# A change to a kernel

A Trainium2 kernel in Tile. Each change is traced through the code before it is run; then its result is given, and at the end why.

## The inputs

From the reference program:

~~~python
kernel_name = 'mk_gnn_preln_d1_gnn_r8_e6f850'
def setup_inputs(seed: int=0):
    np.random.seed(seed)
    _w = jnp.asarray
    def _rec_inputs():
        import jax
        import jax.numpy as jnp
        _gk = jax.random.key(seed)
        x = -0.000202 + 1 * jax.random.normal(jax.random.fold_in(_gk, 1), (12500, 128), jnp.float32)
        _s = jax.random.randint(jax.random.fold_in(_gk, 2), (200000,), 0, 12500, jnp.int32)
        _d = jax.random.randint(jax.random.fold_in(_gk, 3), (200000,), 0, 12500, jnp.int32)
        _loop = jnp.arange(12500, dtype=jnp.int32)
        src = jnp.concatenate([_s, _d, _loop])
        dst = jnp.concatenate([_d, _s, _loop])
        _o = jnp.argsort(dst, stable=True)
        src = src[_o]
        dst = dst[_o]
        edge_attr_20 = -8.62073e-06 + 0.999901 * jax.random.normal(jax.random.fold_in(_gk, 12), (412500, 20), jnp.float32)
        edge_weight = jax.random.uniform(jax.random.fold_in(_gk, 13), (412500,), jnp.float32, 0.0, 0.999999)
        return (x, src, dst, edge_attr_20, edge_weight)
    x, src, dst, edge_attr_20, edge_weight = _rec_inputs()
    def _L0_gnn_setup():
        import jax, jax.numpy as jnp
        import numpy as np
        N_ATOMS = 6250
        N_EDGES = 200000
        N_ATOM_BASIS = 128
        N_RBF = 20
        N_FILTERS = 128
        LOG2 = 0.6931471805599453
        def ssp(x):
            return jax.nn.softplus(x) - LOG2
        key = jax.random.key(seed)
        ks = jax.random.split(key, 16)
        x = jax.random.normal(ks[0], (N_ATOMS, N_ATOM_BASIS), dtype=jnp.float32)
        f_ij = jax.random.normal(ks[1], (N_EDGES, N_RBF), dtype=jnp.float32)
        rcut_ij = jax.random.uniform(ks[2], (N_EDGES,), dtype=jnp.float32)
        idx_i = jnp.sort(jax.random.randint(ks[3], (N_EDGES,), 0, N_ATOMS))
        idx_j = jax.random.randint(ks[4], (N_EDGES,), 0, N_ATOMS)
        s = lambda fi: 1.0 / np.sqrt(fi)
        W_in2f = jax.random.normal(ks[5], (N_ATOM_BASIS, N_FILTERS), dtype=jnp.float32) * s(N_ATOM_BASIS)
        W_f1 = jax.random.normal(ks[6], (N_RBF, N_FILTERS), dtype=jnp.float32) * s(N_RBF)
        b_f1 = jnp.zeros((N_FILTERS,), dtype=jnp.float32)
        W_f2 = jax.random.normal(ks[7], (N_FILTERS, N_FILTERS), dtype=jnp.float32) * s(N_FILTERS)
        b_f2 = jnp.zeros((N_FILTERS,), dtype=jnp.float32)
        W_o1 = jax.random.normal(ks[8], (N_FILTERS, N_ATOM_BASIS), dtype=jnp.float32) * s(N_FILTERS)
        b_o1 = jnp.zeros((N_ATOM_BASIS,), dtype=jnp.float32)
        W_o2 = jax.random.normal(ks[9], (N_ATOM_BASIS, N_ATOM_BASIS), dtype=jnp.float32) * s(N_ATOM_BASIS)
        b_o2 = jnp.zeros((N_ATOM_BASIS,), dtype=jnp.float32)
        return {'x': x, 'f_ij': f_ij, 'rcut_ij': rcut_ij, 'idx_i': idx_i, 'idx_j': idx_j, 'W_in2f': W_in2f, 'W_f1': W_f1, 'b_f1': b_f1, 'W_f2': W_f2, 'b_f2': b_f2, 'W_o1': W_o1, 'b_o1': b_o1, 'W_o2': W_o2, 'b_o2': b_o2}
    _L0_gnn_all = _L0_gnn_setup()
    _L0_gnn_in = {k: v for k, v in _L0_gnn_all.items() if k in ('W_in2f', 'W_f1', 'b_f1', 'W_f2', 'b_f2', 'W_o1', 'b_o1', 'W_o2', 'b_o2')}
    del _L0_gnn_all
    return {'x': x, 'src': src, 'dst': dst, 'edge_attr_20': edge_attr_20, 'edge_weight': edge_weight, 'L0_gnn_W_in2f': _L0_gnn_in['W_in2f'], 'L0_gnn_W_f1': _L0_gnn_in['W_f1'], 'L0_gnn_b_f1': _L0_gnn_in['b_f1'], 'L0_gnn_W_f2': _L0_gnn_in['W_f2'], 'L0_gnn_b_f2': _L0_gnn_in['b_f2'], 'L0_gnn_W_o1': _L0_gnn_in['W_o1'], 'L0_gnn_b_o1': _L0_gnn_in['b_o1'], 'L0_gnn_W_o2': _L0_gnn_in['W_o2'], 'L0_gnn_b_o2': _L0_gnn_in['b_o2']}
~~~

## The kernel

This version passes the check below. Parts that the changes do not touch are left out, as marked.

~~~python
import math
from contextlib import ExitStack
import concourse.bass as bass
import concourse.tile as tile
from concourse import mybir
from concourse.ap import dram_disjoint_views
from concourse.masks import make_identity
from concourse._compat import with_exitstack
F32 = mybir.dt.float32
BF16 = mybir.dt.bfloat16
F16 = mybir.dt.float16
I32 = mybir.dt.int32
AF = mybir.ActivationFunctionType
ALU = mybir.AluOpType
PSUM = bass.MemoryType.PSUM
P = 128
TG = 16
CH = 512
NCHUNK = TG * P // CH
QT = CH // P
SEGS = (59,39,30,27,19,14,8,8)
RW = P + 1
# ... lines 23 to 27 left out
UT = 7
# ... lines 29 to 33 left out
HQ = 7
PV = 120
WIN = PV * QT
SORTED = (6, 11, 16, 21, 25, 30, 35, 39, 43, 47, 51, 55, 60, 64, 69, 73, 78, 82, 87, 91, 96, 101, 105, 110, 115, 119, 124, 130, 135, 140, 145, 150)
# ... lines 38 to 42 left out
def sequence(n_edges):
    permuted = SORTED
    n = NPG + ceil_div(n_edges - NPG * NCHUNK * WIN, NCHUNK * CH)
    off, size = [], []
# ... lines 47 to 80 left out
):
    nc = tc.nc
    N, D = x.shape
    NGA, _, RBF, _ = f_t.shape
    permuted, NG, off, size = sequence(n_edges)
# ... lines 86 to 89 left out
    SUMT = ceil_div(N + P, P)
    parts = next(n for n in range(3, SUMT + 1) if SUMT % n == 0)
# ... lines 92 to 98 left out
    class Segment:
# ... lines 100 to 143 left out
        def read(self, b):
# ... lines 145 to 151 left out
    QN = QT * P
    NQ = ceil_div(N, QN)
    NC = NG * NCHUNK
    NPART = ceil_div(NC, P)
# ... lines 156 to 175 left out
    after = sbuf("after", [P, P], F16)
    rest_of = sbuf("rest_of", [P, P], F16)
    turn = sbuf("turn", [P, NCHUNK, QT])
    places = sbuf("places", [P, P])
# ... lines 180 to 191 left out
    segs = [Segment(k) for k in range(len(SEGS))]
# ... lines 193 to 199 left out
    ln = ctx.enter_context(tc.tile_pool(name="ln", bufs=2))
# ... lines 201 to 257 left out
    def ranges(psum):
        ends = ln.tile([P, 2, NPART], F32, name="ends", bufs=1)
# ... lines 260 to 269 left out
        nc.vector.tensor_reduce(worst, ends, axis=mybir.AxisListType.XY, op=ALU.max)
        nbad = psum.tile([P, QT, P], F32, name="nbad", tag="acc")[:1, 0, :1]
        nc.tensor.matmul(nbad, worst, ones, start=True, stop=True)
        nc.vector.tensor_copy(bad[:, NFLAG - 3:NFLAG - 2], nbad)
    def constants():
        early[0] = load_x(0)
# ... lines 276 to 289 left out
        nc.gpsimd.iota(places, pattern=[[1, P]], base=0, channel_multiplier=0,
                       allow_small_or_imprecise_dtypes=True)
# ... lines 292 to 306 left out
        nc.vector.scalar_tensor_tensor(after, ident, BIG, after, op0=ALU.mult, op1=ALU.add)
# ... lines 308 to 310 left out
    def permute_constants():
# ... lines 312 to 330 left out
        at = ln.tile([P, 1], F32, name="row_at", bufs=1)
# ... lines 332 to 337 left out
        ind = ln.tile([P, 5], F32, name="ind", bufs=1)
        nc.vector.tensor_scalar(ind, places[:, RBF:RBF + 5], at, None, op0=ALU.is_equal)
        for T in sels:
            edge_t = T * P
            half_t = edge_t / 2
            for t, (e0, e1, c) in enumerate(((1.0, 0.0, -edge_t), (0.5, 0.5, -half_t - 1.0),
# ... lines 344 to 347 left out
                w = ln.tile([P, 2], F32, name="sel_w", bufs=1)
# ... lines 349 to 359 left out
    def late_biases(psum):
        nc.vector.tensor_scalar(nbo1, bo1, -1.0, None, op0=ALU.mult)
        b12 = psum.tile([P, QT, P], F32, name="b12_out", tag="acc")[:, 0, :]
        nc.tensor.matmul(b12, bo1.to_broadcast([P, P]), wo2, start=True, stop=True)
        nc.vector.tensor_add(bo2, b12, bo2)
    early = {}
    quads = []
    def make_h(q, psum, halves=False):
        n = min(QT, NTILE - q * QT)
        xb = early.pop(q, None)
        if xb is None:
            xb = load_x(q)
            for _ in range(6 if halves else 3):
                yield
        st = ln.tile([P, QT, 6], F32, name="st")
        mv = ln.tile([P, QT, 2], F32, name="mv")
# ... lines 376 to 378 left out
        if halves:
            yield
        rs = ln.tile([P, QT], F32, name="rs")
# ... lines 382 to 384 left out
        ve = ln.tile([P, QT], F32, name="ve")
        nc.vector.tensor_scalar(ve[:, :n], mv[:, :n, 1], EPS, -0.5, op0=ALU.add, op1=ALU.mult)
        r2 = ln.tile([P, QT], F32, name="r2")
# ... lines 388 to 395 left out
        if halves:
            yield
        xps = psum.tile([P, QT, P], F32, name="xps", tag="acc")
        for i in range(n):
            nc.tensor.transpose(xps[:, i, :], xb[:, i, :], ident)
        if halves:
            yield
        xT = ln.tile([P, QT, P], F32, name="xT")
        nc.scalar.activation(xT[:, :n, :], xps[:, :n, :], AF.Relu)
        yield
        hps = psum.tile([P, QT, P], F32, name="hps", tag="acc")
        for i in range(n):
            nc.tensor.matmul(hps[:, i, :], xT[:, i, :], win, start=True, stop=True)
        if halves:
            yield
        left = ln.tile([P, QT, P], F32, name="left")
        nc.scalar.activation(left[:, :n, :], hps[:, :n, :], AF.Copy)
        hb = ln.tile([P, QT, 3, P], BF16, name="hb")
        nc.scalar.activation(hb[:, :n, 0, :], left[:, :n, :], AF.Copy)
        yield
        nc.vector.tensor_sub(left[:, :n, :], left[:, :n, :], hb[:, :n, 0, :])
        if halves:
            yield
        nc.scalar.activation(hb[:, :n, 1, :], left[:, :n, :], AF.Copy)
        yield
        nc.vector.tensor_sub(hb[:, :n, 2, :], left[:, :n, :], hb[:, :n, 1, :])
        for (b, rows), table in zip(tables, h3_t):
# ... lines 423 to 431 left out
            if q == NQ - 1:
# ... lines 433 to 449 left out
    def x_pieces(t0, n):
# ... lines 451 to 454 left out
        if full:
            pieces.append((P, slice(0, full), slice(n0, n0 + full * P)))
        if rest:
            pieces.append((rest, slice(full, n), slice(n0 + full * P, N)))
# ... lines 459 to 466 left out
    def finish(t0, n, sT, quad, psum, z, xo=None, bank=("v", 3)):
        pieces = x_pieces(t0, n)
        if xo is None:
# ... lines 470 to 480 left out
        v = psum.tile([P, QT, P], F32, name="v_out", tag=bank[0], bufs=bank[1])
# ... lines 482 to 490 left out
    def anyway(edge, quad, psum):
        before = edge.tile([P, P], F32, name="before", bufs=1)
# ... lines 493 to 495 left out
        none = edge.tile([P, SUMT // parts * P], F32, name="none", bufs=1)
        nc.vector.memset(none, 0.0)
        rows = sums[:, :].rearrange("(p a c) f -> a p (c f)", p=P, a=parts)
        for a in range(parts):
            nc.sync.dma_start(rows[a], none)
        with tc.For_i(0, NGA, 1) as g:
# ... lines 502 to 505 left out
            ends = []
            for name, t in (("src", src_t), ("dst", dst_t)):
                e = edge.tile([P, TG], I32, name=name)
                nc.sync.dma_start(e, t[:, bass.ds(g * TG, TG)])
                ends.append(e)
# ... lines 511 to 513 left out
            nc.vector.tensor_copy(src, ends[0])
            a = edge.tile([P, NCHUNK, CH], F32, name="a")
            r = edge.tile([P, NCHUNK, CH], F32, name="r")
            for c in range(NCHUNK):
                z = psum.tile([P, 2, CH], F32, name="z")[:, 0, :]
# ... lines 519 to 522 left out
            count = edge.tile([P, TG], F32, name="count")
            other = edge.tile([P, TG], F32, name="other")
            row = edge.tile([P, TG], I32, name="row")
            for t in range(TG):
                c, i = divmod(t, QT)
                nodes = psum.tile([P, P], F32, name="nodes")
                nc.tensor.transpose(nodes, src[:, t:t + 1].to_broadcast([P, P]), ident)
                same = quad.tile([P, P], F32, name="same")
# ... lines 531 to 533 left out
                nc.vector.scalar_tensor_tensor(mark, nodes, src[:, t:t + 1], before,
                                               op0=ALU.is_equal, op1=ALU.mult,
                                               accum_out=count[:, t:t + 1])
# ... lines 537 to 539 left out
                nc.vector.scalar_tensor_tensor(other[:, one], count[:, one], 0.0, other[:, one],
# ... lines 541 to 543 left out
                nc.gpsimd.indirect_dma_start(
                    out=near.rearrange("p k f -> p (k f)"), out_offset=None, in_=h3[:, :],
                    in_offset=bass.IndirectOffsetOnAxis(ap=ends[1][:, one], axis=0))
                v = psum.tile([P, P], F32, name="v", bufs=3)
# ... lines 548 to 554 left out
                acc = psum.tile([P, P], F32, name="acc")
                nc.tensor.matmul(acc, same, m, start=True, stop=True)
                o = quad.tile([P, P], F32, name="o")
                nc.scalar.activation(o, acc, AF.Copy)
# ... lines 559 to 561 left out
        for t0 in range(0, NTILE, QT):
# ... lines 563 to 565 left out
            tps = psum.tile([P, QT, P], F32, name="t_out", tag="nodes")
# ... lines 567 to 569 left out
            nc.scalar.activation(sT[:, :n, :], tps[:, :n, :], AF.Copy)
            z = psum.tile([P, 2, CH], F32, name="z_out", tag="z")[:, 0, :]
            for _ in finish(t0, n, sT[:, :n, :].rearrange("p c f -> p (c f)"), quad, psum, z):
                pass
    with tc.tile_pool(name="edge", bufs=2) as edge, tc.tile_pool(
        name="quad", bufs=3
    ) as quad, tc.tile_pool(name="psum", bufs=1, space=PSUM) as psum, tc.tile_pool(name="state_ps", bufs=1, space=PSUM) as state_ps:
        NB = 2
        SB = 8
        kept = {}
# ... lines 580 to 587 stand in the diff
                half = seg.tiles(b) * P // 2
                v = seg.views[VIEWS][seg.row(b):seg.row(e), :].rearrange(
                    "(r c) f -> r (c f)", c=half)
                for q in range(0, 2 * (e - b), P):
                    n = min(P, 2 * (e - b) - q)
                    for r in range(low, half - low, ZN * ZR):
                        w = min(ZN * ZR, half - low - r)
                        todo.append((
                            v[q:q + n, r * RW:(r + w) * RW].rearrange("r (k f) -> r k f", f=ZR * RW),
                            zero[:n, None, :].to_broadcast([n, w // ZR, ZR * RW]),
                            int(b != seg.b0)))
            full = (NBLK - 1) // BG * BG
            for b, e in ((0, seg.b0), (seg.b0, min(seg.b1, full)), (seg.b1, full)):
                if b < e:
                    put(b, e, seg.low)
            for b in range(full, NBLK):
# ... lines 604 to 606 left out
                for r in range(2):
                    r0 = seg.row(b) + r * half + low
                    todo.append((seg.views[VIEWS][r0:r0 + n * ZR, :]
                                 .rearrange("(q c) f -> q (c f)", c=ZR), zero[:n, :], 1))
            return todo
        class Group:
            def __init__(self, g):
                self.g = g
                self.seg = next(s for s in segs if s.g0 * NCHUNK <= g * NCHUNK < s.c1)
# ... lines 616 to 624 left out
                i = g - self.seg.g0
# ... lines 626 to 637 left out
                if g not in permuted:
# ... lines 639 to 654 left out
            def columns(self):
                if len(self.cols) == 3:
                    w, src_i, _ = self.cols
                    part = edge.tile([P, SB * TG], I32, name="part", bufs=1)
                    nc.vector.tensor_scalar(part[:, :w], src_i[:, :w], 7, None,
                                            op0=ALU.logical_shift_right)
                    blk = edge.tile([P, SB * TG], F32, name="blk")
                    nc.vector.tensor_copy(blk[:, :w], part[:, :w])
# ... lines 663 to 689 left out
            def hidden(self, c):
                z = psum.tile([P, 2, CH], F32, name="z")
# ... lines 692 to 696 left out
            def hidden_exp(self, c):
# ... lines 698 to 705 left out
            def blocks(self, c):
                inb = quad.tile([P, QT, NBLK], F16, name="inb", bufs=4)
                nc.vector.tensor_tensor(
                    inb, count_ps[:, None, :NBLK].to_broadcast([P, QT, NBLK]),
# ... lines 710 to 712 left out
            def rank(self, c):
# ... lines 714 to 716 left out
                    self.slot = edge.tile([P, TG], I32, name="slot", bufs=4)
# ... lines 718 to 720 left out
                for i, at in enumerate(seg.cleared):
# ... lines 722 to 724 left out
                    if i == 0:
                        self.limit(6 * len(segs), ALU.is_gt, seg.low, used[:, :, :seg.b1])
                    else:
                        self.limit(6 * len(segs) + 1, ALU.is_gt, seg.low,
                                   used[:, :, seg.b1:NBLK - 1])
                        self.limit(6 * len(segs) + 2, ALU.is_gt, seg.low_last,
# ... lines 731 to 734 left out
            def rank_end(self, c):
# ... lines 736 to 738 left out
                if self.g * NCHUNK + c == seg.c1 - 1:
                    self.pass_on()
                    i = 6 * segs.index(seg)
# ... lines 742 to 773 left out
                at = quad.tile([WP, CH], BF16, name="at")
# ... lines 775 to 777 left out
            def bias(self, c):
                v = psum.tile([P, QT, P], F32, name="v", bufs=3)
# ... lines 780 to 783 left out
                else:
                    nc.scalar.activation(v, spread(bf2, QT), AF.Copy)
# ... lines 786 to 797 left out
            def picked(self, c, ps):
                hg = quad.tile([P, QT, P], F32, name="hg", bufs=2)
                for i in range(QT):
                    j = c * QT + i
                    nc.scalar.activation(hg[:, i, :], ps[:, i, :], AF.Copy,
                                         scale=self.rcut[:, j:j + 1])
                return hg
            def message(self, c, v, hg):
                if c % 2 == 0:
                    kept["o"] = quad.tile([P, 2 * QT, RW], F32, name="o", bufs=4)
# ... lines 808 to 812 left out
                for i in range(QT):
                    j = c * QT + i
                    put = nc.gpsimd.indirect_dma_start(
# ... lines 816 to 822 left out
                    for names in due:
                        for name in names:
                            tc.add_manual_dep(
                                put.ins, name,
# ... lines 827 to 829 left out
        apart = segs[0].c1
        def quad_room():
            return quad.tile([P, QT, P], F32, name="xo", bufs=6).rearrange("p c f -> p (c f)")
        class Permuted(Group):
# ... lines 834 to 836 left out
            def rows(self, c):
# ... lines 838 to 841 left out
                if c % 2 == 0:
                    self.near_p = quad_room().bitcast(BF16)
# ... lines 844 to 847 left out
            def columns(self):
                pass
            def hidden(self, c):
                z = psum.tile([P, 2, CH], F32, name="z")
                ev = self.from_.ev[c // 2]
                for k in range(2):
                    for q in range(3):
                        nc.tensor.matmul(z[:, k, :], w1s[:, q, :], ev[:3 * WR, k, :],
# ... lines 856 to 860 left out
            def blocks(self, c):
                if c < NCHUNK - 1:
                    return
                for h in range(2):
# ... lines 865 to 867 left out
                    inb = quad.tile([P, QT, NBLK], F16, name="inb", bufs=4)
                    nc.vector.tensor_tensor(
                        inb, count_ps[:, None, :NBLK].to_broadcast([P, QT, NBLK]),
# ... lines 871 to 879 left out
            def rank_end(self, c):
# ... lines 881 to 895 left out
                if h and self.g == seg.here[-1] and seg is not sorts[-1]:
# ... lines 897 to 904 left out
            def window(self, c):
                self.at_w = self.from_.ev[c // 2][3 * WR:, c % 2, :]
# ... lines 907 to 914 left out
            def picked(self, c, ps):
                hg = quad.tile([P, QT, P], F32, name="hg", bufs=2)
                s = self.from_.scalars
                for i in range(QT):
                    j = c * QT + i
                    nc.scalar.activation(hg[:, i, :], ps[:, i, :], AF.Copy, scale=s[:, j, 0:1])
                return hg
            def message(self, c, v, hg):
                if c % 2 == 0:
                    kept["o"] = quad.tile([P, 2 * QT, RW], F32, name="o", bufs=4)
# ... lines 925 to 938 left out
                statics.append((fix[w * FIXED:(w + 1) * FIXED, :].rearrange("(t p) f -> p t f", p=P),
                                o[:, 2:, :]))
        statics = []
        class Permute:
            def __init__(self, g):
                self.g = g
                i = permuted.index(g)
# ... lines 946 to 973 stand in the diff
                if self.early:
                    a0 = rows_at + 5 * NC + 8 + self.w0 // NCHUNK % 2 * (256 + 2 * QB)
                    assert a0 + 256 + 2 * QB <= NTILE * P
                    col = early_room[:, a0:a0 + 256]
                    self.inb_room = early_room[:, a0 + 256:a0 + 256 + 2 * QB].bitcast(F16)
                else:
                    col = ln.tile([P, QT, P], F32, name="col", tag="left", bufs=2)
                    col = col.rearrange("p c f -> p (c f)")
                    self.inb_room = ln.tile([P, QT, 3, P], BF16, name="inb_r", tag="hb", bufs=2)
                    self.inb_room = self.inb_room.rearrange("p c k f -> p (c k f)").bitcast(F16)
# ... lines 984 to 986 left out
                self.part, self.inside = at(36).bitcast(I32), at(52).bitcast(I32)
                self.pc = at(68, 4 * TG).rearrange("p (t i) -> p t i", i=4)
                self.rel, self.blk, self.top, self.s, self.pos, self.diff = (
                    at(132 + i * TG) for i in range(6))
                self.o = at(132 + 6 * TG, TG // 2).bitcast(F16)
# ... lines 992 to 998 stand in the diff
                    t = t.rearrange("p c f -> p (c f)")
                self.slabs[c] = t
                nc.sync.dma_start(t.rearrange("p (j k i) -> p j k i", j=QT, k=4)[:, :, 0, :],
                                  p_f[self.w0 + c])
            def columns(self):
# ... lines 1004 to 1006 left out
                nc.vector.tensor_scalar(self.part, src, 7, None, op0=ALU.logical_shift_right)
                nc.vector.tensor_scalar(self.inside, src, P - 1, None, op0=ALU.bitwise_and)
                pc = self.pc
                nc.vector.tensor_copy(self.blk, self.part)
# ... lines 1011 to 1025 left out
            def blocks(self, j):
                if j < 3:
                    inb = self.inb_room[:, j * QB:(j + 1) * QB].rearrange("p (t b) -> p t b", b=NBLK)
                else:
                    inb = quad.tile([P, QT, NBLK], F16, name="inb", bufs=4)
                nc.vector.tensor_tensor(
                    inb, count_ps[:, None, :NBLK].to_broadcast([P, NCHUNK, NBLK]),
# ... lines 1033 to 1035 left out
            def count(self, j):
                self.acc = self.bank()[:, :QB]
                for i in range(j):
                    nc.tensor.matmul(self.acc, every, self.inb[i], start=i == 0, stop=False)
                nc.tensor.matmul(self.acc, after, self.inb[j], start=j == 0, stop=True)
            def top_of(self, j):
                nc.vector.tensor_reduce(self.top[:, j * NCHUNK:(j + 1) * NCHUNK],
                                        self.acc.rearrange("p (t b) -> p t b", b=NBLK),
                                        axis=mybir.AxisListType.X, op=ALU.max)
            def static(self):
# ... lines 1046 to 1048 left out
            def prefix(self):
                self.acc = self.bank()[:, :TG]
                nc.tensor.matmul(self.acc, after, self.o, start=True, stop=False,
                                 skip_group_check=True)
                for d in range(1, QT):
                    nc.tensor.matmul(self.acc[:, d * NCHUNK:], every, self.o[:, :TG - d * NCHUNK],
                                     start=False, stop=d == QT - 1, skip_group_check=True)
            def position(self):
                shift_by = float(CH - FIXED)
                nc.vector.scalar_tensor_tensor(self.diff, self.acc, -BIG - shift_by, self.s,
                                               op0=ALU.add, op1=ALU.subtract)
                nc.vector.tensor_tensor(most_over, most_over, self.acc, op=ALU.max)
# ... lines 1061 to 1063 left out
            def prepare(self, c):
                slab = self.slabs[c].rearrange("p (j k i) -> p j k i", j=QT, k=4)
# ... lines 1066 to 1068 left out
                nc.vector.tensor_copy(
                    slab[:, :, 0, RBF + 1:RBF + 5],
                    self.pc.rearrange("p (j c) i -> p j c i", c=NCHUNK)[:, :, c, :])
                for k in range(2):
                    nc.vector.tensor_sub(slab[:, :, k + 1, :], slab[:, :, k, :], top[:, :, k, :, 1])
                nc.vector.tensor_tensor(slab[:, :, 3, :],
                                        places[:, None, :WR].to_broadcast([P, QT, WR]),
                                        of_c(self.rel)[:, :, None].to_broadcast([P, QT, WR]),
                                        op=ALU.is_equal)
# ... lines 1078 to 1084 stand in the diff
                                            op0=ALU.is_equal)
# ... lines 1086 to 1099 stand in the diff
                    w, i = divmod(j, QT)
                    nc.tensor.matmul(self.acc[:, j, :],
                                     self.ev[w // 2][:3 * WR, w % 2, i * P:(i + 1) * P],
                                     sels[self.seg.T][:, w % 2 * 2 + i if i < 2 else 0, :],
                                     start=True, stop=True)
            def read(self):
                self.scalars = edge.tile([P, TG, 4], F32, name="scalars")
                nc.scalar.activation(self.scalars, self.acc, AF.Copy)
        permutes = {g: Permute(g) for g in permuted}
        def sorting(k, phase):
            for g, p in permutes.items():
                for f in p.plan.get((k - g * NCHUNK, phase), ()):
                    f()
        def all_moved():
# ... lines 1114 to 1128 stand in the diff
                    T = seg.read(b)
                    n = next(n for n in range(self.size, 0, -1)
                             if n == 1 or n * T <= UT and b % self.size % n == 0
                             and b % self.size + n <= self.size
                             and b + n <= NBLK and seg.read(b + n - 1) == T)
                    k = ceil_div(T, UT)
# ... lines 1135 to 1137 left out
                self.m, self.to, self.acc, self.done = {}, {}, {}, []
                self.banks = [("acc", 1)]
            def load(self, u):
                if u >= len(self.units):
# ... lines 1142 to 1148 stand in the diff
                        m[:, :nb * n, :].rearrange("p (b t) f -> p b (t f)", b=nb),
                        self.seg.table[r:r + nb * T * P, :]
                        .rearrange("(b p t) f -> p b t f", p=P, t=T)[:, :, t0:t0 + n, :]
                        .rearrange("p b t f -> p b (t f)"))
                n = max(n, 0)
                if n < nt:
                    assert nb == 1
# ... lines 1156 to 1161 left out
            def compare(self, u):
                b0, nb, t0, nt = self.units[u]
                n = nb * nt
                to = edge.tile([P, UT, P], F32, name="to", bufs=4)
                k = max(0, min(nt, self.seg.tiles(b0) - t0)) * nb
                for p, a, e in ((P, 0, k), (self.seg.kw, k, n)):
                    if a < e:
                        nc.vector.tensor_tensor(
                            to[:p, a:e, :], count_ps[:p, None, :].to_broadcast([p, e - a, P]),
                            self.m[u][:p, a:e, P:].to_broadcast([p, e - a, P]), op=ALU.is_equal)
                self.to[u] = to
            def add(self, u):
                b0, nb, t0, nt = self.units[u]
                m, to = self.m.pop(u), self.to.pop(u)
                for j in range(nb * nt):
# ... lines 1177 to 1189 stand in the diff
                    p = P if t < self.seg.tiles(b) else self.seg.kw
                    nc.tensor.matmul(self.acc[b // self.size][:, i, :], m[:p, j, :P], to[:p, j, :],
                                     start=t == 0, stop=t == self.seg.read(b) - 1)
                    if t == self.seg.read(b) - 1 and (i == self.size - 1 or b == NBLK - 1):
                        self.done.append(b)
                        owed.append(self)
            def ends(self, u):
                b0, nb, t0, nt = self.units[u]
                b = b0 + nb - 1
                return t0 + nt == self.seg.read(b) and (b % self.size == self.size - 1 or b == NBLK - 1)
            def keep(self):
                for b in self.done:
                    b0 = b // self.size * self.size
                    acc = self.acc.pop(b // self.size)
# ... lines 1204 to 1206 left out
                    if self.seg is segs[0]:
                        nc.scalar.activation(sums_b, acc[:, :b + 1 - b0, :], AF.Copy)
                    else:
                        nc.vector.tensor_add(sums_b, sums_b, acc[:, :b + 1 - b0, :])
                self.done = []
        groups = {}
        LG, LW, LR, LZ = 10, 6, 6, 4
        def of(k):
            return groups[k // NCHUNK], k % NCHUNK
# ... lines 1216 to 1222 stand in the diff
                make(*of(j))
                made[name] = j
        def pairs(make):
            return lambda g, c: None if c % 2 else make(g, c)
        def rows(g, c):
            g.rows(c)
        def blocks(g, c):
            if c == 0:
                g.columns()
            g.blocks(c)
        def hidden(g, c):
            g.hidden(c)
        def hidden_exp(g, c):
            g.hidden_exp(c)
# ... lines 1237 to 1251 left out
        def step(k, units=(), aside=()):
            def has(j):
                return 0 <= j < NCH
            group((k + LG) // NCHUNK)
            part("rows", min(k + LW, 2 * k + 3, NEXT if k < NEXT - 3 else NCH), rows)
# ... lines 1257 to 1268 stand in the diff
            if k == permuted[-1] * NCHUNK:
                all_moved()
            if has(k + 1):
                g, c = of(k + 1)
# ... lines 1273 to 1276 left out
            if has(k + 2):
                g, c = of(k + 2)
                ps[k + 2] = psum.tile([P, QT, P], F32, name="picked", tag="v", bufs=3)
                g.pick(c, ats.pop(k + 2), ps[k + 2])
                if k + 2 > 0:
                    bs[k + 2] = g.bias(c)
            part("window", k + 3, window)
            for c in owed:
# ... lines 1285 to 1296 stand in the diff
            part("blocks", min(k + LR + 1, 2 * k + 3), blocks)
            for r in tops:
# ... lines 1299 to 1306 stand in the diff
            for r in ready[:-1]:
                for _ in r:
                    pass
            for r in ready[-1:]:
                next(r, None)
                tops.append(r)
            sorting(k, "ready")
            for c, u in units:
                c.load(u + AHEAD)
        zeros = {}
        units = {}
        collects = [Collect(seg) for seg in segs]
        AHEAD = 3
        clears = [(seg, d) for seg in segs for d in clear(seg)]
        jobs = [(segs[0], 0), *((seg, 1) for seg in segs)]
        due = [seg.cleared[i] - 12 + 2 * (seg is not segs[0]) for seg, i in jobs]
        todo = [sum(seg is s and (d[2] == i or s is not segs[0]) for s, d in clears)
                for seg, i in jobs]
        t0, i = 0, 0
        while i < len(jobs):
            j = max(range(i, len(jobs)), key=lambda j: sum(todo[i:j + 1]) / (due[j] - t0))
            n = sum(todo[i:j + 1])
            for m in range(n):
                zeros.setdefault(t0 + m * (due[j] - t0) // n, []).append(clears.pop(0))
            t0, i = due[j], j + 1
        at = [seg.c1 + 9 for seg in segs[:-1]]
        work = [sum(seg.read(b) for b in range(NBLK)) for seg in segs[:-1]]
# ... lines 1334 to 1343 left out
        for i, c in enumerate(collects[:-1]):
            for u, (_, nb, _, nt) in enumerate(c.units):
                pos = max(pos, at[i])
                todo.append((int(pos), c, u))
                pos += nb * nt / rate[i]
        i, k = 0, todo[0][0]
        while i < len(todo):
            ends = 0
            units[k] = []
            while i < len(todo) and todo[i][0] <= k and len(units[k]) < 2:
                _, c, u = todo[i]
# ... lines 1355 to 1361 stand in the diff
            pending = []
            for q, xo in homes:
                n = min(QT, NTILE - q * QT)
# ... lines 1365 to 1367 left out
                pending.append((xo, pieces))
# ... lines 1369 to 1379 left out
        XK = (permuted[-1] + 2) * NCHUNK
        assert XK < NCH - 50
        def early_homes():
            for q in range(NX):
                if q < 6:
                    yield q, quad.tile([P, QT, P], F32, name="xo", bufs=6)
                elif q < 12:
                    yield q, ln.tile([P, QT, P], F32, name="xo", tag=("xb", "xT", "left")[q // 2 - 3],
                                     bufs=2)
                else:
                    t = ln.tile([P, QT, 3, P], BF16, name="xo", tag="hb", bufs=2)
                    yield q, as_quad(t.rearrange("p c k f -> p (c k f)")[:, :2 * CH].bitcast(F32))
        def late_homes():
            t = None
# ... lines 1394 to 1400 stand in the diff
                        t = edge.tile([P, NCHUNK, CH], BF16, name="xr", tag="rel", bufs=3)
                        t = t.rearrange("p c e -> p (c e)").bitcast(F32)
                    else:
# ... lines 1404 to 1406 left out
        def rest():
# ... lines 1408 to 1421 left out
            yield from ranges(psum)
            late_biases(psum)
        def side():
            others = rest()
            for i in range(1000):
                if i % HQ == 0 and 2 + i // HQ < NQ:
                    quads.append(make_h(2 + i // HQ, psum, True))
# ... lines 1429 to 1431 left out
                if i >= 5 and next(others, 1) and not quads and 2 + i // HQ >= NQ:
                    return
                yield
                for m in list(quads):
                    if next(m, 1):
                        quads.remove(m)
# ... lines 1438 to 1444 stand in the diff
            relative(0)
            shift(0)
            group(0)
            early[1] = load_x(1)
            next(h[0])
            part("hidden", 0, hidden)
            part("blocks", 0, blocks)
            next(h[0])
            ready = ranks(0)
            next(ready)
            next(h[0])
            part("exp", 0, hidden_exp)
            part("log", 0, hidden_log)
            next(ready, None)
            made["rank"] = 0
            next(h[0])
            part("rows", 1, rows)
# ... lines 1462 to 1467 left out
            for k in range(-3, max(NCH, max(units) + 1)):
                for seg, d in zeros.get(k, ()):
                    seg.clears[d[2]].append(nc.sync.dma_start(*d[:2]).ins.name)
                now = units.get(k, ())
                for c, u in now:
                    if u == 0:
                        for i in range(AHEAD):
                            c.load(i)
                step(k, now, [aside] if k > NEXT - 3 else ())
# ... lines 1477 to 1493 left out
            over = psum.tile([P, QT, P], F32, name="over", tag="acc")[:1, 0, :1]
# ... lines 1495 to 1504 left out
            last.banks = [("acc", 1), ("v", 3)]
            z = psum.tile([P, 2, CH], F32, name="z_out", tag="z")
            outs = []
            for q in range(NQ):
                n = min(QT, NTILE - q * QT)
                sT = kept["agg"][:, q * QT:q * QT + n, :].rearrange("p c f -> p (c f)")
                outs.append(finish(q * QT, n, sT, quad, psum, z[:, q % 2, :], xs[q]))
            def stages(q):
                for d in (1, 2, 3, 4, 5):
                    if 0 <= q - d < NQ:
                        next(outs[q - d], None)
            for u in range(AHEAD + 1):
                last.load(u)
# ... lines 1518 to 1520 left out
            for u in range(len(last.units)):
                last.load(u + AHEAD + 1)
# ... lines 1523 to 1535 left out
            for q in range(q, NQ + 5):
                stages(q)
    missed = nc.values_load(flag[0:1, 0:1], min_val=0, max_val=P)
    with tc.If(missed > 0):
        with tc.tile_pool(name="any_e", bufs=2) as edge, tc.tile_pool(
            name="any_q", bufs=2
        ) as quad, tc.tile_pool(name="any_ps", bufs=1, space=PSUM) as psum:
            anyway(edge, quad, psum)
_WEIGHTS = ["W_in2f", "W_f1", "b_f1", "W_f2", "b_f2", "W_o1", "b_o1", "W_o2", "b_o2"]
def kernel(**inputs):
# ... lines 1546 to 1551 left out
    permuted, n_groups, off, length = sequence(n_edges)
    size = TG * P
    pad = -n_edges % size
# ... lines 1555 to 1562 left out
    def chunks(a, mode="constant"):
        a = np.asarray(a)
        out = np.zeros((n_groups * NCHUNK, CH) + a.shape[1:], a.dtype)
        for c, (e, n) in enumerate(zip(off, length)):
# ... lines 1567 to 1569 left out
            elif mode == "spread":
                out[c, n:] = np.arange(CH - n) * P % x.shape[0]
        return out
    def windows(a, fill=0):
        a = np.asarray(a)
        out = np.full((len(permuted) * NCHUNK, QT, P) + a.shape[1:], fill, a.dtype)
        for i, g in enumerate(permuted):
# ... lines 1577 to 1580 left out
    p_f = np.zeros((len(permuted) * NCHUNK, P, QT, WR), np.float32)
    p_f[..., :n_rbf] = windows(edge_attr).transpose(0, 2, 1, 3)
    p_f[..., n_rbf] = windows(inputs["edge_weight"]).transpose(0, 2, 1)
    p_i = np.zeros((len(permuted), P, 2 * TG + NCHUNK), np.int32)
    for i, a in enumerate((windows(inputs["src"], 1 << 20), windows(inputs["dst"]))):
        a = a.reshape(len(permuted), NCHUNK, QT, P).transpose(0, 3, 2, 1)
        p_i[:, :, i * TG:(i + 1) * TG] = a.reshape(len(permuted), P, TG)
# ... lines 1588 to 1606 left out
    args = [
        nc.dram_tensor(f"in_{k}", a.shape, mybir.dt.from_np(a.dtype), kind="ExternalInput").ap()
        for k, a in arrays.items()
    ]
    args.append(nc.dram_tensor("out_0", x.shape, F32, kind="ExternalOutput").ap())
# ... lines 1612 to 1615 left out
~~~

## The check

Each version is built for the chip and then run in the instruction-level simulator with its race detector on. The run must end, and the outputs must be finite and agree with the reference within bounds. A version can fail by a data race, a semaphore race, a deadlock, NaN or inf, wrong values, a read of memory that it has not written, or a refusal by the build. The simulator fills memory that was never written with NaN and refuses most reads of bytes that still belong to an earlier tile. Tile gives a tile its slot at its first write; tiles of one tag take their slots in the order in which the code first writes them, while other ready work may be reordered; a deadlock over slots is found when the kernel is built.

## Change 1, to the kernel above

~~~diff
--- before.py
+++ after.py
@@ -580,8 +580,8 @@
         NEXT = table_of.index(1) - 1
         free = state_ps.tile([P, CH], F32, name="free")[:, :QB]
         free_v = free.rearrange("p (t b) -> p t b", b=NBLK)
-        bank = state_ps.tile([P, QT, P], F32, name="count_ps")
-        count_ps, room_ps = bank[:, 0, :], bank[:, 1:, :]
+        bank = state_ps.tile([P, CH], F32, name="count_ps")
+        count_ps, room_ps = bank[:, :P // 2].bitcast(F16), bank[:, P // 2:]
         def clear(seg):
             todo = []
             def put(b, e, low):
@@ -946,28 +946,31 @@
                 self.w0 = i * NCHUNK
                 self.seg = next(s for s in segs if g in s.here)
                 self.early = (g + 1) * NCHUNK < apart
-                assert self.early or g * NCHUNK - 18 > NEXT + HQ * NQ - 6
+                assert self.early or g * NCHUNK - 19 > NEXT + HQ * NQ - 6
                 self.slabs, self.hot, self.ev, self.inb = {}, {}, {}, {}
                 self.plan = plan = {}
                 def put(at, phase, f, *args):
                     plan.setdefault((at, phase), []).append(lambda: f(*args))
-                put(-18, "ready", self.load)
-                put(-17, "ready", self.columns)
+                put(-19, "ready", self.load)
+                put(-18, "ready", self.columns)
                 for j in range(NCHUNK):
-                    put(-17 + j, "ready", self.blocks, j)
-                    put(-16 + j, "product", self.count, j)
-                    put(-15 + j, "taken", self.top_of, j)
-                    put(-13 + j, "ready", self.slab, j)
-                put(-12, "ready", self.static)
-                put(-11, "product", self.prefix)
-                put(-10, "taken", self.position)
+                    put(-18 + j, "ready", self.blocks, j)
+                    put(-17 + j, "product", self.count, j)
+                    put(-16 + j, "taken", self.top_of, j)
+                    put(-14 + j, "ready", self.slab, j)
+                put(-13, "ready", self.static)
+                put(-12, "product", self.prefix)
+                put(-11, "taken", self.position)
                 for c in range(NCHUNK):
-                    put(-10 + c, "ready", self.prepare, c)
-                    put(-9 + c, "product", self.move, c)
+                    put(-11 + c, "ready", self.prepare, c)
+                    put(-9 + c // 2 * 2, "product", self.move, c)
+                for c in range(0, NCHUNK, 2):
                     put(-8 + c, "moved", self.moved, c)
                 put(-5, "product", self.extract)
-                put(-4, "moved", self.read)
+                put(-4, "taken", self.read)
             def bank(self):
+                if not self.early:
+                    return room_ps
                 t = psum.tile([P, QT, P], F32, name="acc_p", tag="acc")
                 return t.rearrange("p c f -> p (c f)")
             def load(self):
@@ -992,7 +995,7 @@
                 nc.sync.dma_start(self.ints, p_i[self.w0 // NCHUNK])
             def slab(self, c):
                 if self.early:
-                    t = edge.tile([P, UT, RW], F32, name="m", bufs=6).rearrange("p u f -> p (u f)")
+                    t = edge.tile([P, UT, RW], F32, name="m", bufs=5).rearrange("p u f -> p (u f)")
                     t = t[:, :QT * P]
                 else:
                     t = ln.tile([P, QT, P], F32, name="slab", tag=("xb", "xT")[c % 2], bufs=2)
@@ -1078,7 +1081,7 @@
                 hot = []
                 for j in range(QT):
                     if j % 2 == 0:
-                        to = edge.tile([P, 2 * CH], BF16, name="hot")
+                        to = edge.tile([P, 2 * CH], BF16, name="hot", bufs=4)
                     h = to[:, j % 2 * CH:(j % 2 + 1) * CH]
                     at = j * NCHUNK + c
                     nc.vector.tensor_scalar(h, slots_of, self.pos[:, at:at + 1], None,
@@ -1086,14 +1089,15 @@
                     hot.append(h)
                 self.hot[c] = hot
             def move(self, c):
-                self.acc = self.bank()
+                if c % 2 == 0:
+                    self.z = psum.tile([P, 2, CH], F32, name="z")
                 parts = self.slabs.pop(c).bitcast(BF16).rearrange("p (j n h) -> p j n h", j=QT, h=2)
                 for j, h in enumerate(self.hot.pop(c)):
-                    nc.tensor.matmul(self.acc, parts[:, j, :, 1], h, start=j == 0, stop=j == QT - 1)
+                    nc.tensor.matmul(self.z[:, c % 2, :], parts[:, j, :, 1], h, start=j == 0,
+                                     stop=j == QT - 1)
             def moved(self, c):
-                if c % 2 == 0:
-                    self.ev[c // 2] = quad_room().bitcast(BF16).rearrange("p (w e) -> p w e", w=2)
-                nc.scalar.activation(self.ev[c // 2][:, c % 2, :], self.acc, AF.Copy)
+                self.ev[c // 2] = quad_room().bitcast(BF16).rearrange("p (w e) -> p w e", w=2)
+                nc.scalar.activation(self.ev[c // 2], self.z, AF.Copy)
             def extract(self):
                 self.acc = self.bank()[:, :TG * 4].rearrange("p (j i) -> p j i", i=4)
                 for j in range(TG):
@@ -1114,15 +1118,14 @@
             worst = ln.tile([P, 1], F32, name="worst_rel", bufs=1)
             nc.vector.tensor_reduce(worst, most_over, axis=mybir.AxisListType.X, op=ALU.max)
             nc.vector.tensor_scalar(worst, worst, BIG + CH - FIXED - 0.5, None, op0=ALU.is_gt)
-            nbad = psum.tile([P, QT, P], F32, name="nbad", tag="acc")[:1, 0, :1]
+            nbad = room_ps[:1, :1]
             nc.tensor.matmul(nbad, worst, ones, start=True, stop=True)
             k = 6 * len(segs) + 3
             nc.vector.tensor_copy(bad[:, k:k + 1], nbad)
         class Collect:
             def __init__(self, seg):
                 self.seg = seg
-                self.size = QT if seg is segs[-1] else QT - 1
-                self.twin = seg.g0 > permuted[-1] + 1
+                self.size = QT
                 self.units = []
                 b = 0
                 while b < NBLK:
@@ -1142,7 +1145,7 @@
                     return
                 b, nb, t0, nt = self.units[u]
                 T, r = self.seg.tiles(b), self.seg.row(b)
-                m = edge.tile([P, UT, RW], F32, name="m", bufs=6)
+                m = edge.tile([P, UT, RW], F32, name="m", bufs=5)
                 n = min(nt, T - t0)
                 if n > 0:
                     nc.sync.dma_start(
@@ -1177,13 +1180,6 @@
                     b, t = b0 + j // nt, t0 + j % nt
                     i = b % self.size
                     if i == 0 and t == 0:
-                        turns.append(b)
-                    if i == 0 and t == 0 and self.size < QT:
-                        if self.twin and len(turns) % 2:
-                            self.acc[b // self.size] = psum.tile([P, QT, P], F32, name="acc")
-                        else:
-                            self.acc[b // self.size] = room_ps
-                    elif i == 0 and t == 0:
                         tag, bufs = self.banks[b // QT % len(self.banks)]
                         self.acc[b // QT] = psum.tile([P, QT, P], F32, name="acc", tag=tag,
                                                       bufs=bufs)
@@ -1216,7 +1212,6 @@
         hgs, ats, vs, bs = {}, {}, {}, {}
         compared = []
         owed = []
-        turns = []
         made = {}
         def part(name, upto, make):
             for j in range(made.get(name, -1) + 1, min(upto, NCH - 1) + 1):
@@ -1257,12 +1252,13 @@
             for out_, in_ in statics:
                 nc.sync.dma_start(out_, in_)
             statics.clear()
+            sorting(k, "moved")
             part("log", min(k + LZ - 2, made["exp"]), pairs(hidden_log))
+            part("exp", min(k + LZ - 1, made["hidden"]), pairs(hidden_exp))
             if has(k):
                 g, c = of(k)
                 g.message(c, vs.pop(k), hgs.pop(k))
             if aside:
-                sorting(k, "moved")
                 sorting(k, "taken")
             for m in aside:
                 next(m, None)
@@ -1285,12 +1281,12 @@
                 c.keep()
             owed.clear()
             if not aside:
-                sorting(k, "moved")
                 sorting(k, "taken")
+            part("hidden", k + LZ, pairs(hidden))
+            sorting(k, "product")
             for c, u in compared:
                 c.add(u)
             compared.clear()
-            sorting(k, "product")
             for c, u in units:
                 c.compare(u)
                 compared.append((c, u))
@@ -1299,8 +1295,6 @@
                 for _ in r:
                     pass
             tops.clear()
-            part("exp", min(k + LZ - 1, made["hidden"]), pairs(hidden_exp))
-            part("hidden", k + LZ, pairs(hidden))
             upto = max(made["rank"], min(k + LR, 2 * k + 3))
             ready = [ranks(j) for j in range(made["rank"] + 1, upto + 1)]
             made["rank"] = upto
@@ -1355,7 +1349,7 @@
                 units[k].append((c, u))
                 i += 1
                 ends += c.ends(u)
-                if ends > c.twin:
+                if ends:
                     break
             k += 1
         def x_ahead(homes):
@@ -1394,7 +1388,7 @@
             for q in range(NX, NQ):
                 i = (q - NX) % 2
                 if NX + 6 <= q < NX + 8:
-                    t = edge.tile([P, 2 * CH], BF16, name="xh", tag="hot").bitcast(F32)
+                    t = edge.tile([P, 2 * CH], BF16, name="xh", tag="hot", bufs=4).bitcast(F32)
                     i = 0
                 elif i == 0:
                     if q < NX + 6:
@@ -1438,7 +1432,9 @@
                 yield
         with tc.manual_schedule():
             constants()
-            nc.scalar.activation(count_ps, places, AF.Copy)
+            halves = ln.tile([P, P], F16, name="halves", bufs=1)
+            nc.vector.tensor_copy(halves, places)
+            nc.scalar.activation(bank[:, :P // 2], halves.bitcast(F32), AF.Copy)
             h = [make_h(q, psum) for q in range(2)]
             next(h[0])
             next(h[0])
~~~

### Trace

1. Hunks in order.
   - 580: `bank` becomes [P, 512] F32 in one PSUM bank. `count_ps` is its first 64 words seen as 128 F16, and `room_ps` is the other 448 words, now 2-D.
   - 946: the `Permute` plan starts a step earlier. `move` runs in pairs at -9 and -7, `moved` at -8 and -6, and `read` changes phase. Later sorts use `room_ps` in `bank()`.
   - 992 and 1142: tag `m` goes from 6 to 5 slots. 1078 and 1394: tag `hot` gets 4 slots.
   - 1086: `move` writes tag `z` (2 banks), and `moved` evacuates both halves at once.
   - 1114: `nbad` moves to `room_ps`.
   - 1121, 1177, 1216, 1355: `Collect` uses groups of four on tag `acc`; `twin` and `turns` go.
   - 1257, 1285, 1299: `moved`, `exp`, `hidden` and `product` move within `step`.
   - 1438: `count_ps` is filled through `halves`.

2. Fill of `count_ps`. VectorE writes `halves` in full from `places` (0..127, exact in F16). ScalarE then copies `halves.bitcast(F32)`, 64 words, into `bank[:, :P // 2]`. Would F16 written to PSUM be wrong? The Trainium skill's PSUM page says narrow writes to PSUM replace whole words. This write is 4-byte, so that rule is met. Can an fp32 Copy alter the bits? Each word's high half is an odd integer in F16, 0x3C00 to 0x57F0, so every word is a normal fp32, neither NaN nor subnormal. An identity with scale 1 returns it exactly. Later VectorE reads are F16 at 2-byte alignment, which the same page allows. They mix F16 with F32 inputs in `is_equal`, which is exact for these integers. Closed.

3. Width of `room_ps`. It has 448 columns. N = 12500 gives about 98 or 99 blocks, so QB = 4 x NBLK is about 392 to 396, and `[:, :QB]` fits. `prefix` takes 16 columns and `extract` 64. `self.bank()[:, :TG * 4].rearrange(...)` needs a 2-D view, and it is 2-D now.

4. Does PE writing `room_ps` collide with VectorE reading `count_ps` in that bank? Both are views of one tile, and Tile orders same-bank pairs of different engines within a tensor. The bits cleared by `start=True` do not touch data, and `count_ps` is never accumulated onto.

5. Overlap of users of `room_ps`. For one sort: count j at -17+j "product", top_of j at -16+j "taken". "taken" stands before "product" in a step, so top_of(0) at -16 precedes count(1) at -16. top_of(3) is at -13, before static ("ready", -13), prefix at -12 and position at -11. extract is at -5 and read at -4. The smallest gap between sorts is 4 groups, 16 steps (for example 60 and 64). The next count(0) then falls at -1 relative to the earlier group, after its read at -4. `all_moved` runs at k = 600, after the read for group 150 at 596. No overlap.

6. Tag `z`, one slot of two banks. 4g-9 is odd. At odd k: `part("exp", k + 3)` takes an even chunk and reads z; `hidden` has an odd upper chunk, so the pair gives None; then "product" writes z for both c = 0 and c = 1. At even k+1: "moved" reads z early, and only then does `hidden` claim z for chunk k+5. The next odd step's exp reads it before the move at -7. Each tile is read before the next is claimed. Does `hidden_log` still read z? Its body is left out; the printed split supports exp as the reader, but that is not shown. Accumulation groups: c = 0 and c = 1 are in different banks, so a `start` in one leaves the other alone.

7. Is exp's earlier place too early for its input? At odd k, `made["hidden"]` is k+3 from the step before. log precedes exp, and its bound `made["exp"]` is k+2 from the step before, so it is unchanged. Consumers: hidden of chunk 0 of a permuted group is at -4 and reads `ev[0]`, made at -8. For chunk 2 it is at -2, with `ev[1]` from -6. `extract` at -5 reads both. `read` at -4 "taken" precedes `part("blocks", ...)`, which reaches chunk 3 of that group at -4. Ordered.

8. Tag `hot`, 4 slots. prepare(0) at -11 and prepare(1) at -10 write two tiles each, four in all. move(0) and move(1) at -9 "product" free them before prepare(2) at -9 "ready". prepare(3) at -8 fills up again, and the moves are at -7. Four is exactly enough. Two `xh` tiles come later under the same bufs.

9. Tag `m`, 5 slots. Early slabs: four are live from -11 to -9. Main loop: a step comparing u and u+1 has u+2, u+3 and u+4 loaded by its end, five live; add(u-1) ran earlier in the step. At the start of a collector: two units left in `compared` plus load 0, 1, 2 makes five. The six-slot case needed a last unit and unit 0 of the next collector in one step, which `if ends: break` now prevents. Tail: four loads, then `last.load(u + AHEAD + 1)`, so u..u+4 if add(u) falls in the same trip. The trip's body is left out; at u = 0 exactly five are live. A lagging add would block here, but no printed line shows a lag.

10. Tag `acc`, one slot, now held by `Collect` from a group's first add until `keep`. Can two groups be open? Units do not cross a group (`b % self.size + n <= self.size`). A step stops after a unit that ends one, and `keep` stands before `add` in the next step. So only one is open. Other users: early `bank()` ends by (g+1)*4 < 236, while the first collector starts from c1 + 9 = 245. `make_h` and the rest of the `side` work are bounded by the assert against NEXT + HQ*NQ. `nbad` left `acc` for this reason. In the aside steps an early bank is still released at "taken", ahead of `next(m, None)`, `read` included.

11. The assert: first late group 60 gives 240 - 19 = 221, against NEXT + 175 - 6. It holds for NEXT below 52. If the first table covers 512 nodes at about 33 edges each, NEXT is at most near 32. How `table_of` is filled is left out.

12. PSUM banks: free 1, bank 1, z 2, v 3, acc 1 make 8. SBUF: `hot` +4096 B, `m` -3612 B, `halves` +256 B, a growth of about 740 B; the total cannot be formed.

13. Weighing. No printed line gives a fault. The riskiest new access is the sort's use of the single `z` slot between hidden pairs. It closes with the odd steps for `move`, and with `sorting(k, "moved")` ahead of `part("hidden", ...)`. The remaining doubts are the exact five slots of `m` in the unseen tail, who reads z in log, and 740 B of SBUF. The forecast is that the version passes.

Verdict before the run: it passes the check (chance of passing: 73 in 100).

### Result

The version passed the check.

## Why change 1 passed

A near version deadlocked:

~~~text
DeadlockException: Deadlock detected!
Tile nbad_43541 (needed by I-43542, InstMatmult from kernel.py::1122) is waiting for a slot of tag 'acc' of pool 'psum' (bufs=1); all of that tag's slots are held by acc_43266.
Tile m_43669 (needed by I-43670, InstDMACopy from kernel.py::1151) is waiting for a slot of tag 'm' (without tag= or offset=, a tile's tag is its name) of pool 'edge' (bufs=5); all of that tag's slots are held by m_43285, m_43351, m_43448, m_43514, m_43586.
If the tiles on a line above must be live at the same time, raise bufs= for their tag or give some of them another tag.
  line 1606, in kernel: with tile.TileContext(nc) as tc:
~~~

From that version to this one:

~~~diff
--- before.py
+++ after.py
@@ -1119,5 +1119,5 @@
             nc.vector.tensor_reduce(worst, most_over, axis=mybir.AxisListType.X, op=ALU.max)
             nc.vector.tensor_scalar(worst, worst, BIG + CH - FIXED - 0.5, None, op0=ALU.is_gt)
-            nbad = psum.tile([P, QT, P], F32, name="nbad", tag="acc")[:1, 0, :1]
+            nbad = room_ps[:1, :1]
             nc.tensor.matmul(nbad, worst, ones, start=True, stop=True)
             k = 6 * len(segs) + 3
@@ -1433,5 +1433,7 @@
         with tc.manual_schedule():
             constants()
-            nc.scalar.activation(count_ps, places, AF.Copy)
+            halves = ln.tile([P, P], F16, name="halves", bufs=1)
+            nc.vector.tensor_copy(halves, places)
+            nc.scalar.activation(bank[:, :P // 2], halves.bitcast(F32), AF.Copy)
             h = [make_h(q, psum) for q in range(2)]
             next(h[0])
~~~

The place where it could most easily have broken is the single `acc` slot. `Collect` now takes it at a group's first `add` and gives it up only after `keep`, in a later step. `all_moved` runs at `k == permuted[-1] * NCHUNK`, 600, in the middle of collecting.

The near version's `all_moved` still took `psum.tile(..., name="nbad", tag="acc")`. The message names that tile as `nbad_43541`, waiting on `acc_43266`. The five `m` slots were full too, so `m_43669` could not be loaded. In `step`, `all_moved()` stands before `c.keep()` and `c.add(u)`, so likely the held group's remaining adds, or its `keep`, stood behind the `nbad` matmul in the fixed order; the message does not say which.

The line `nbad = room_ps[:1, :1]` removes the request. `room_ps` belongs to the permanent `bank` and is idle then: the last sort's `read` is at 596. The rule, from the code and the message: a tile of a one-slot tag cannot be first written while an earlier tile of that tag still awaits work ordered after it.

The second differing hunk fills `bank[:, :P // 2]` through `halves.bitcast(F32)`, a 4-byte PSUM write. The near run stopped while building, so what the old line would do was not run.

The trace in hindsight. Step 10 decided it: "`nbad` left `acc` for this reason." Step 5 adds that the last `read`, at 596, precedes `all_moved` at 600.

Step 9's five live `m` tiles agree with the five holders in the message; its tail rested on left-out lines, as did the z reader in step 6, `NEXT` in step 11 and the SBUF total in step 12. The pass settles these doubts for the build and the simulator. Step 2's fill, with a 4-byte write and F16 reads, is also supported by the pass in the simulator; on a chip it was not run.

To carry over. When a change makes a one-slot PSUM tag stay held across steps, list every other allocation of that tag, one-off checks included, and confirm that each falls outside the held span or uses other storage.
